# A change to a kernel

A Trainium2 kernel in raw Bass. Each change is traced through the code before it is run; then its result is given, and at the end why.

## The kernel

This version passes the check below. Parts that the changes do not touch are left out, as marked.

~~~python
from contextlib import ExitStack
import concourse.bass as bass
from concourse import mybir
P = 128
ALU = mybir.AluOpType
ACT = mybir.ActivationFunctionType
F32 = mybir.dt.float32
F32R = mybir.dt.float32r
BF16 = mybir.dt.bfloat16
# ... lines 10 to 15 stand in the diff
def sweep(eng, count, ring, low, high, body):
    first, end = 1 - low // ring, (count - high) // ring
    def written_out(i):
        body(i // ring, i % ring, lambda d: 0 <= i + d < count)
    for i in range(-high, first * ring):
        written_out(i)
    with eng.Fori(first, end) as j:
        for s in range(ring):
            body(j, s, lambda d: True)
    for i in range(end * ring, count - low):
        written_out(i)
def sage_kernel(nc, x_in, src_in, dst_in, weights, out):
    N, D = x_in.shape
    E = src_in.shape[0]
    K = D // P
    NODE_TILES = -(-N // P)
    LAST_ROWS = N - (NODE_TILES - 1) * P
    EDGE_TILES = -(-E // P)
    EDGES = EDGE_TILES * P
# ... lines 35 to 38 left out
    with ExitStack() as ctx:
        def sb(name, shape, dt):
            return ctx.enter_context(nc.sbuf_tensor(name, shape, dt))
        def sem(name):
            return ctx.enter_context(nc.semaphore(name))
        def sems(name, n):
            return [sem(f"{name}{i}") for i in range(n)]
        node_x = nc.dram_tensor("node_x", [NODE_TILES * P, D], F32).ap()
        edge_table = nc.dram_tensor("edge_table", [EDGES + 1, D], F32).ap()
        edge_records = nc.dram_tensor("edge_records", [EDGES, 4], F32).ap()
        bank = [ctx.enter_context(nc.psum_tensor(f"bank{i}", [P, 512], F32)) for i in range(8)]
# ... lines 50 to 57 left out
        ones = sb("ones", [P, P], F32)
        ident = sb("ident", [P, P], F32)
        below = sb("below", [P, P], F32)
        above = sb("above", [P, P], F32)
        upto = sb("upto", [P, P], F32)
# ... lines 63 to 68 stand in the diff
        lo_i = sb("lo_i", [P, EDGE_TILES], I32)
# ... lines 70 to 80 stand in the diff
        start = sb("start", [P, P], F32)
# ... lines 82 to 98 stand in the diff
        owner_f = sb("owner_f", [P, P], F32)
        owner_f2 = sb("owner_f2", [P, P], F32)
        owner = sb("owner", [P, P], I32)
        gathered = sb("gathered", [P, EDGE_RING, D], F32)
        gather_idx = sb("gather_idx", [P, EDGE_RING], I32)
        same = sb("same", [P, EDGE_RING, P], F32R)
# ... lines 105 to 114 left out
        x_tile = sb("x_tile", [P, NODE_RING, D], F32)
        residual = sb("residual", [P, NODE_RING, D], F32)
        owner_idx = sb("owner_idx", [P, NODE_RING], I32)
        edge_row = sb("edge_row", [P, NODE_RING, D], F32)
# ... lines 119 to 125 left out
        ln_mean = sb("ln_mean", [P, NODE_RING, 2], F32)
        ln_std = sb("ln_std", [P, NODE_RING], F32)
        ln_rstd = sb("ln_rstd", [P, NODE_RING], F32)
# ... lines 129 to 137 left out
        consts = sem("consts")
# ... lines 139 to 144 left out
        prep = sem("prep")
        prep_pe = sem("prep_pe")
        diag_done = sem("diag_done")
        row_done = sem("row_done")
        hot_t_done = sem("hot_t_done")
        hot2_done = sem("hot2_done")
        in_tile_done = sem("in_tile_done")
        table_copied = sem("table_copied")
# ... lines 153 to 159 stand in the diff
        sorted_ready = sem("sorted_ready")
        sdiag_done = sem("sdiag_done")
        srow_done = sem("srow_done")
        srow_copied = sem("srow_copied")
        owner_ready = sem("owner_ready")
        e_idx = sem("e_idx")
        e_gathered = sems("e_gathered", EDGE_RING)
        e_turned = sem("e_turned")
# ... lines 168 to 183 left out
        n_idx = sem("n_idx")
        n_gathered = sems("n_gathered", NODE_RING)
# ... lines 186 to 189 left out
        n_summed = sem("n_summed")
# ... lines 191 to 193 left out
        n_std = sem("n_std")
        n_rstd = sem("n_rstd")
        n_out = sem("n_out")
# ... lines 197 to 203 left out
        def reach(eng, s, value):
            if not isinstance(value, int) or value > 0:
                eng.wait_ge(s, value)
        class Phase:
            def __init__(self, l, count, ring):
                self.l, self.count, self.ring = l, count, ring
            def at(self, j, s, d):
                return j * self.ring + (s + d), (s + d) % self.ring, j + (s + d) // self.ring
            def tiles(self, t):
                return t + (self.l * self.count + 1)
            def slot(self, slot, turn):
                per_layer = -(-(self.count - slot) // self.ring)
                return turn * DMA + (self.l * per_layer + 1) * DMA
# ... lines 217 to 228 left out
        def _(sp):
# ... lines 230 to 257 left out
            sp.dma_start(src_i[0:EDGE_ROWS, :], src_in.rearrange("(p t) -> p t", t=EDGE_TILES)
                         ).then_inc(graph_loaded, DMA)
            load_weights(0, "plr")
            load_biases(0)
            for s in range(EDGE_RING):
                sp.wait_ge(scattered[s], DMA * EDGE_TILES // EDGE_RING)
            sp.dma_start(sorted_record[:], edge_records.rearrange("(t p) c -> p t c", p=P)
                         ).then_inc(sorted_loaded, DMA)
            for l in range(LAYERS):
# ... lines 267 to 269 left out
                sp.wait_ge(bias_done["l"], l + 1)
                sp.dma_start(edge_table[BIAS_ROW:BIAS_ROW + 1, :], bias["l"][0:1, :]
                             ).then_inc(bias_stored, DMA)
                ph = edges(l)
                def store_edges(j, s, alive):
                    t, slot, turn = ph.at(j, s, 0)
                    sp.wait_ge(e_out, ph.tiles(t))
                    sp.dma_start(edge_table[bass.ds(t * P, P), :], edge_out[:, slot, :]
                                 ).then_inc(e_stored[slot], DMA)
                sweep(sp, EDGE_TILES, EDGE_RING, 0, 0, store_edges)
                if l + 1 < LAYERS:
                    load_biases(l + 1)
                    load_weights(l + 1, "r")
                ph = nodes(l)
# ... lines 284 to 291 stand in the diff
                                     ).then_inc(n_loaded[slot], DMA)
                        if l == LAYERS - 1:
                            rows = P if not isinstance(t, int) or t < NODE_TILES - 1 else LAST_ROWS
                            if not isinstance(t, int) or t >= NODE_RING:
# ... lines 296 to 303 stand in the diff
                        sp.dma_start(target[bass.ds(t * P, rows), :], y[0:rows, slot, :]
# ... lines 305 to 311 stand in the diff
            def triangle(buf, compare, sign=1):
                nc.gpsimd.affine_select(out=buf[:], in_=ones[:], compare_op=compare, fill=0.0, base=0,
                                        pattern=[[sign, P]], channel_multiplier=-sign).then_inc(consts, 1)
            nc.gpsimd.memset(dst_i[:], PAD_NODE).then_inc(pads_done, 1)
            nc.gpsimd.memset(src_i[:], 0).then_inc(pads_done, 1)
            nc.gpsimd.memset(ones[:], 1.0).then_inc(memset_done, 1)
            pool.wait_ge(memset_done, 1)
            triangle(ident, ALU.is_equal)
            triangle(below, ALU.is_gt, -1)
            triangle(above, ALU.is_gt)
            triangle(upto, ALU.is_ge)
            nc.gpsimd.iota(column_no[:], pattern=[[1, P]], base=0, channel_multiplier=0,
                           allow_small_or_imprecise_dtypes=True).then_inc(consts, 1)
# ... lines 325 to 392 stand in the diff
                for k in range(K):
                    nc.tensor.matmul(psum, a_low[:, k, :], w_high[m][:, k, :], start=(k == 0), stop=False)
                    nc.tensor.matmul(psum, a_high[:, k, :], w_low[m][:, k, :], start=False, stop=False)
                    last = nc.tensor.matmul(psum, a_high[:, k, :], w_high[m][:, k, :],
                                            start=False, stop=(k == K - 1))
                return last
            def shift_product(m, of, l):
                pe.wait_ge(shift_done, l)
                pe.wait_ge(w_loaded[of], DMA * (l + 1))
                if l > 1:
                    pe.wait_ge(bias_done[m], l)
                for k in range(K):
# ... lines 405 to 411 stand in the diff
                nc.tensor.matmul(bank[0][:, 0:P], hot_lo_b[:, s, :], hot_hi_b[:, s, :],
                                 start=first, stop=last, skip_group_check=True)
                nc.tensor.matmul(bank[1][:, 0:P], hot_hi_b[:, s, :], hot_lo_b[:, s, :],
                                 start=first, stop=last, skip_group_check=True).then_inc(counted, 1)
# ... lines 416 to 422 left out
            pe.wait_ge(prep, 2)
            nc.tensor.matmul(bank[2][:, 0:P], above[:], table[:, 1, :], start=True, stop=True
                             ).then_inc(prep_pe, 1)
            nc.tensor.matmul(bank[3][:, 0:P], count_lh[:], above[:], start=True, stop=True
                             ).then_inc(prep_pe, 1)
            pe.wait_ge(prep, 6)
            nc.tensor.matmul(bank[4][:, 0:P], upto[:], count_lh[:], start=True, stop=False)
            nc.tensor.matmul(bank[4][:, 0:P], total_cols[:], above[:], start=False, stop=True
# ... lines 431 to 464 stand in the diff
            with pe.Fori(1, EDGE_TILES // EDGE_RING) as j:
                for s in range(EDGE_RING):
                    spread_tile(j, s, False)
            for l in range(LAYERS):
# ... lines 469 to 473 left out
                def edge_step(j, s, alive):
                    if alive(1):
# ... lines 476 to 478 left out
                        else:
                            pe.wait_ge(e_gathered[slot], ph.slot(slot, turn))
                        reach(pe, e_xt_low, ph.tiles(t - EDGE_RING))
                        for k in range(K):
                            last = nc.tensor.transpose(bank[slot][:, k * P:(k + 1) * P],
                                                       gathered[:, slot, k * P:(k + 1) * P], ident[:])
                        last.then_inc(e_turned, 1)
                    if alive(-2):
# ... lines 487 to 489 left out
                        split_product(bank[6 + slot][:], agg_high, agg_low, "l").then_inc(e_product, 1)
                    if alive(-1):
# ... lines 492 to 495 left out
                        for k in range(K):
# ... lines 497 to 499 left out
                            last = nc.tensor.matmul(bank[4 + slot][:, cols], h_high[:, cols],
# ... lines 501 to 514 left out
                def node_step(j, s, alive):
                    if alive(1):
# ... lines 517 to 522 left out
                        for k in range(K):
                            last = nc.tensor.transpose(bank[slot][:, k * P:(k + 1) * P],
                                                       x_tile[:, slot, k * P:(k + 1) * P], ident[:])
                        last.then_inc(n_turned, 1)
                    if alive(0):
                        t, slot, turn = ph.at(j, s, 0)
                        pe.wait_ge(n_xt_low, ph.tiles(t))
                        reach(pe, n_summed, ph.tiles(t - NODE_RING))
                        split_product(bank[3 + slot][:], xt_high[:, slot], xt_low[:, slot], "r"
                                      ).then_inc(n_product, 1)
# ... lines 533 to 539 stand in the diff
                    act.wait_ge(affine_loaded, 2 * DMA * l)
                    for k in range(K):
                        last = nc.scalar.activation(w_high[m][:, k, :], stage[m][:, k, :], ACT.Identity,
                                                    scale=gain[:, k:k + 1])
                else:
                    last = nc.scalar.activation(w_high[m][:], stage[m][:], ACT.Identity)
                last.then_inc(w_high_done[m], 1)
            high_of("p", 0)
            high_of("l", 0)
            def copy_table(t):
                act.wait_ge(table_added, t + 1)
                if not isinstance(t, int) or t > 0:
                    act.wait_ge(looked_up, t)
                nc.scalar.activation(table[:, 0, :], bank[5][:, 0:P], ACT.Identity).then_inc(table_copied, 1)
# ... lines 554 to 563 left out
            def in_std_of(t, base, slot):
                act.wait_ge(in_s_mean, t + (base + 1))
                nc.scalar.activation(in_std[:, slot:slot + 1], in_mean[:, slot, 1:2], ACT.Sqrt,
                                     bias=eps[:]).then_inc(in_s_std, 1)
            def in_norm(t, base, slot, buf):
                act.wait_ge(in_s_off, t + (base + 1))
                nc.scalar.activation(buf[:, slot, :], buf[:, slot, :], ACT.Identity,
                                     bias=in_off[:, slot:slot + 1], scale=in_rstd[:, slot:slot + 1]
                                     ).then_inc(in_s_done, 1)
            for l in range(LAYERS):
                if l:
                    act.wait_ge(n_product, NODE_TILES * l)
# ... lines 576 to 578 left out
                def edge_step(j, s, alive):
                    if l == 0 and alive(2):
                        t, slot, turn = ph.at(j, s, 2)
                        in_std_of(t, 0, slot)
                    if alive(1):
                        t, slot, turn = ph.at(j, s, 1)
                        act.wait_ge(e_turned, ph.tiles(t))
# ... lines 586 to 591 stand in the diff
                        reach(act, e_product, ph.tiles(t - 1))
                        nc.scalar.activation(agg_high[:], agg[:, slot], ACT.Identity).then_inc(e_agg_high, 1)
                    if alive(0):
                        t, slot, turn = ph.at(j, s, 0)
# ... lines 596 to 604 stand in the diff
                if l + 1 < LAYERS:
                    high_of("p", l + 1)
                    high_of("l", l + 1)
                ph = nodes(l)
                def node_step(j, s, alive):
# ... lines 610 to 612 left out
                    if alive(1):
# ... lines 614 to 616 left out
                        nc.scalar.activation(xt_high[:, slot].rearrange("p k m -> p (k m)"), bank[slot][:],
                                             turned_act).then_inc(n_xt_high, 1)
                    if l + 1 < LAYERS:
                        if alive(-1):
                            t, slot, turn = ph.at(j, s, -1)
# ... lines 622 to 639 stand in the diff
                if l and m != "l":
                    for k in range(K):
                        last = V.scalar_tensor_tensor(
                            out=w_low[m][:, k, :], in0=stage[m][:, k, :], scalar=gain[:, k:k + 1],
                            in1=w_high[m][:, k, :].bitcast(F32), op0=ALU.mult, op1=ALU.subtract)
                else:
                    last = V.tensor_tensor(w_low[m][:], stage[m][:], w_high[m][:].bitcast(F32), ALU.subtract)
                last.then_inc(w_low_done[m], 1)
            def shifted_bias(m, l):
                dve.wait_ge(bias_loaded[m], DMA * (l + 1))
# ... lines 650 to 655 left out
            dve.wait_ge(graph_loaded, 2 * DMA)
            V.tensor_scalar(hi_i[:], dst_i[:], 7, None, ALU.arith_shift_right).then_inc(digits, 1)
            V.tensor_scalar(lo_i[:], dst_i[:], 127, None, ALU.bitwise_and).then_inc(digits, 1)
            V.tensor_copy(dst_f[:], dst_i[:]).then_inc(digits, 1)
            dve.wait_ge(digits, 4)
            V.tensor_copy(hi_f[:], hi_i[:]).then_inc(digits, 1)
            V.tensor_copy(lo_f[:], lo_i[:]).then_inc(digits, 1)
# ... lines 663 to 676 left out
            V.tensor_copy(count_lh[:], bank[0][:, 0:P]).then_inc(prep, 1)
            V.tensor_copy(table[:, 1, :], bank[1][:, 0:P]).then_inc(prep, 1)
            dve.wait_ge(prep_pe, 2)
            dve.wait_ge(prep, 2)
            V.tensor_reduce(tile_start[:], bank[2][:, 0:P], mybir.AxisListType.X, ALU.add).then_inc(prep, 1)
            V.tensor_reduce(column_total[:], table[:, 1, :], mybir.AxisListType.X, ALU.add).then_inc(prep, 1)
            dve.wait_ge(prep, 4)
            V.tensor_scalar(start[:], bank[3][:, 0:P], tile_start[:], None, ALU.add).then_inc(prep, 1)
            V.tensor_scalar(total_cols[:], ones[:], column_total[:], None, ALU.mult).then_inc(prep, 1)
            dve.wait_ge(prep_pe, 3)
            V.tensor_scalar(has_edges[:], count_lh[:], 0.0, None, ALU.is_gt).then_inc(prep, 1)
            V.tensor_scalar(owner_f[:], bank[4][:, 0:P], -1.0 - BIAS_ROW, None, ALU.add).then_inc(prep, 1)
            dve.wait_ge(prep, 8)
# ... lines 690 to 758 stand in the diff
                dve.drain()
                V.bn_aggr(in_mean[:, slot, :], in_stats[:, slot, :]).then_inc(in_s_mean, 1)
            def in_scale(t, base, slot):
                dve.wait_ge(in_s_std, t + (base + 1))
                V.reciprocal(in_rstd[:, slot:slot + 1], in_std[:, slot:slot + 1]).then_inc(in_s_rstd, 1)
                dve.wait_ge(in_s_rstd, t + (base + 1))
                V.scalar_tensor_tensor(out=in_off[:, slot:slot + 1], in0=in_mean[:, slot, 0:1], scalar=-1.0,
                                       in1=in_rstd[:, slot:slot + 1], op0=ALU.mult, op1=ALU.mult
                                       ).then_inc(in_s_off, 1)
# ... lines 768 to 775 left out
            for l in range(LAYERS):
# ... lines 777 to 780 left out
                def edge_step(j, s, alive):
                    if l == 0 and alive(2):
                        t, slot, turn = ph.at(j, s, 2)
                        in_moments(t, 0, slot, gathered, e_gathered[slot], ph.slot(slot, turn))
                    if alive(0):
# ... lines 786 to 807 stand in the diff
                        dve.wait_ge(e_summed, ph.tiles(t))
                        if isinstance(t, int) and t == 0:
                            V.tensor_copy(agg[:, slot].rearrange("p k m -> p (k m)"), bank[4 + slot][:]
                                          ).then_inc(e_agg, 1)
                        else:
                            dve.wait_ge(e_agg, ph.tiles(t - 1))
                            dve.wait_ge(e_masks, ph.tiles(t))
                            for k in range(K):
                                last = V.scalar_tensor_tensor(
# ... lines 817 to 819 left out
                            last.then_inc(e_agg, 1)
# ... lines 821 to 823 left out
                    if alive(0):
                        t, slot, turn = ph.at(j, s, 0)
                        dve.wait_ge(e_projected, ph.tiles(t))
                        reach(dve, e_h_low, ph.tiles(t - 1))
                        V.tensor_tensor(h_pre[:], bank[2 + slot][:], bias["p"][:], ALU.add
                                        ).then_inc(e_h_pre, 1)
                        dve.wait_ge(e_h_high, ph.tiles(t))
# ... lines 831 to 839 stand in the diff
                    for k in range(K):
                        last = V.tensor_scalar(shift_cols[:, k, :], ones[:], shift[:, k:k + 1], None, ALU.mult)
                    last.then_inc(shift_done, 1)
# ... lines 843 to 846 left out
                def node_step(j, s, alive):
# ... lines 848 to 854 left out
                    if l + 1 < LAYERS and alive(-1):
                        t, slot, turn = ph.at(j, s, -1)
                        dve.wait_ge(n_relu, ph.tiles(t))
# ... lines 858 to 863 stand in the diff
                        dve.wait_ge(n_gathered[slot], ph.slot(slot, turn))
                        reach(dve, n_stored[slot], ph.slot(slot, turn - 1))
                        V.tensor_tensor(y[:, slot, :], bank[3 + slot][:], edge_row[:, slot, :], ALU.add
                                        ).then_inc(n_summed, 1)
                        if l == LAYERS - 1:
                            dve.wait_ge(n_summed, ph.tiles(t))
                            last_layer = Phase(0, NODE_TILES, NODE_RING)
# ... lines 871 to 886 stand in the diff
    import concourse.bacc as bacc
    from concourse.bass_utils import run_bass_kernel_spmd
    nc = bacc.Bacc("TRN2", target_bir_lowering=False, num_devices=1)
    arrays = {}
    def given(name, a):
        a = np.ascontiguousarray(a)
        arrays[name] = a
        return nc.dram_tensor(name, a.shape, mybir.dt.from_np(a.dtype), kind="ExternalInput").ap()
# ... lines 895 to 913 left out
~~~

## The check

Each version is built for the chip and then run in the instruction-level simulator with its race detector on. The run must end, and the outputs must be finite and agree with the reference within bounds. A version can fail by a data race, a semaphore race, a deadlock, NaN or inf, wrong values, a read of memory that it has not written, or a refusal by the build. The simulator fills memory that was never written with NaN and refuses most reads of bytes that still belong to an earlier tile.

## Change 1, to the kernel above

~~~diff
--- before.py
+++ after.py
@@ -10,6 +10,7 @@
 I32 = mybir.dt.int32
 EPS = 1e-5
 LAYERS = 3
+CONSTS = 12
 DMA = 16
 EDGE_RING = 2
 NODE_RING = 3
@@ -63,6 +64,9 @@
         column_no = sb("column_no", [P, P], F32)
         partition_no = sb("partition_no", [P, 1], F32)
         eps = sb("eps", [P, 1], F32)
+        ones_b = sb("ones_b", [P, P], BF16)
+        digit_b = sb("digit_b", [P, P], BF16)
+        ident_b = sb("ident_b", [P, P], BF16)
         dst_i = sb("dst_i", [P, EDGE_TILES], I32)
         src_i = sb("src_i", [P, EDGE_TILES], I32)
         hi_i = sb("hi_i", [P, EDGE_TILES], I32)
@@ -70,11 +74,10 @@
         dst_f = sb("dst_f", [P, EDGE_TILES], F32)
         hi_f = sb("hi_f", [P, EDGE_TILES], F32)
         lo_f = sb("lo_f", [P, EDGE_TILES], F32)
-        hot_hi = sb("hot_hi", [P, EDGE_RING, P], F32)
-        hot_lo = sb("hot_lo", [P, EDGE_RING, P], F32)
         hot_hi_b = sb("hot_hi_b", [P, EDGE_RING, P], BF16)
         hot_lo_b = sb("hot_lo_b", [P, EDGE_RING, P], BF16)
-        diag = sb("diag", [P, EDGE_RING, 2, P], F32)
+        diag_hi = sb("diag_hi", [P, EDGE_RING, P], BF16)
+        diag_lo = sb("diag_lo", [P, EDGE_RING, P], BF16)
         hot_t = sb("hot_t", [P, EDGE_RING, P], F32)
         count_lh = sb("count_lh", [P, P], F32)
         table = sb("table", [P, 2, P], F32)
@@ -82,17 +85,16 @@
         column_total = sb("column_total", [P, 1], F32)
         tile_start = sb("tile_start", [P, 1], F32)
         total_cols = sb("total_cols", [P, P], F32)
-        scratch = sb("scratch", [P, P], F32)
-        scratch2 = sb("scratch2", [P, P], F32)
+        unused = sb("unused", [P, 3, EDGE_RING, P], F32)
         rank_start = sb("rank_start", [P, EDGE_TILES], F32)
         rank_in_tile = sb("rank_in_tile", [P, EDGE_TILES], F32)
-        rank_f = sb("rank_f", [P, EDGE_TILES], F32)
         rank_i = sb("rank_i", [P, EDGE_TILES], I32)
         edge_count = sb("edge_count", [P, EDGE_TILES], F32)
         record = sb("record", [P, EDGE_TILES, 4], F32)
         scatter_rank = sb("scatter_rank", [P, EDGE_RING], I32)
         scatter_record = sb("scatter_record", [P, EDGE_RING, 4], F32)
         sorted_record = sb("sorted_record", [P, EDGE_TILES, 4], F32)
+        sorted_dst = sb("sorted_dst", [P, EDGE_TILES], F32)
         sorted_src = sb("sorted_src", [P, EDGE_TILES], I32)
         dst_row = sb("dst_row", [P, 1 + EDGES], F32)
         has_edges = sb("has_edges", [P, P], F32)
@@ -153,7 +155,8 @@
         table_added = sem("table_added")
         looked_up = sem("looked_up")
         rank_read = sem("rank_read")
-        records_ready = sem("records_ready")
+        ranked = sem("ranked")
+        sorted_dst_ready = sem("sorted_dst_ready")
         scatter_copied = sem("scatter_copied")
         scattered = sems("scattered", EDGE_RING)
         sorted_loaded = sem("sorted_loaded")
@@ -284,8 +287,8 @@
                 source = x_in if l == 0 else node_x
                 target = out if l == LAYERS - 1 else node_x
                 def move_nodes(j, s, alive):
-                    if alive(2):
-                        t, slot, turn = ph.at(j, s, 2)
+                    if alive(3):
+                        t, slot, turn = ph.at(j, s, 3)
                         rows = P if not isinstance(t, int) or t < NODE_TILES - 1 or l else LAST_ROWS
                         reach(sp, n_turned, ph.tiles(t - NODE_RING))
                         sp.dma_start(x_tile[0:rows, slot, :], source[bass.ds(t * P, rows), :]
@@ -296,8 +299,8 @@
                                 sp.wait_ge(n_out, ph.tiles(t - NODE_RING))
                             sp.dma_start(residual[0:rows, slot, :], x_in[bass.ds(t * P, rows), :]
                                          ).then_inc(n_residual[slot], DMA)
-                    if alive(-2):
-                        t, slot, turn = ph.at(j, s, -2)
+                    if alive(-1):
+                        t, slot, turn = ph.at(j, s, -1)
                         last = isinstance(t, int) and t == NODE_TILES - 1 and l == LAYERS - 1
                         rows = LAST_ROWS if last else P
                         sp.wait_ge(n_out, ph.tiles(t))
@@ -305,7 +308,7 @@
                                      ).then_inc(n_stored[slot], DMA)
                 if l:
                     all_nodes_stored(sp, l - 1)
-                sweep(sp, NODE_TILES, NODE_RING, -2, 2, move_nodes)
+                sweep(sp, NODE_TILES, NODE_RING, -1, 3, move_nodes)
             all_nodes_stored(sp, LAYERS - 1)
         @block.gpsimd
         def _(pool):
@@ -325,68 +328,83 @@
             nc.gpsimd.iota(partition_no[:], pattern=[[1, 1]], base=0, channel_multiplier=1,
                            allow_small_or_imprecise_dtypes=True).then_inc(consts, 1)
             nc.gpsimd.memset(eps[:], EPS).then_inc(consts, 1)
+            nc.gpsimd.memset(ones_b[:], 1.0).then_inc(consts, 1)
+            nc.gpsimd.memset(digit_b[:], float(P)).then_inc(consts, 1)
+            nc.gpsimd.memset(ident_b[:], 0.0).then_inc(memset_done, 1)
+            pool.wait_ge(memset_done, 2)
+            nc.gpsimd.affine_select(out=ident_b[:], in_=ident_b[:], compare_op=ALU.not_equal, fill=1.0, base=0,
+                                    pattern=[[1, P]], channel_multiplier=-1).then_inc(consts, 1)
             nc.gpsimd.memset(x_tile[:], 0.0).then_inc(consts, 1)
             nc.gpsimd.memset(residual[:], 0.0).then_inc(consts, 1)
-            pool.wait_ge(records_ready, 1)
-            def scatter(j, s, alive):
-                t = j * EDGE_RING + s
+            def indexed(count, ring, copy, issue):
+                copy(0, 0, 0, True)
+                groups = count // ring
+                for s in range(ring):
+                    copy((s + 1) // ring, (s + 1) % ring, s + 1, False)
+                    issue(0, s, s)
+                with pool.Fori(1, groups - 1) as j:
+                    for s in range(ring):
+                        copy(j + (s + 1) // ring, (s + 1) % ring, j * ring + (s + 1), False)
+                        issue(j, s, j * ring + s)
+                for t in range((groups - 1) * ring, count):
+                    if t + 1 < count:
+                        copy((t + 1) // ring, (t + 1) % ring, t + 1, False)
+                    else:
+                        copy(None, None, count, False)
+                    issue(t // ring, t % ring, t)
+            def copy_record(j, s, t, first):
+                if j is None:
+                    pool.wait_ge(scatter_copied, 2 * t)
+                    return
+                if not first:
+                    pool.wait_ge(scatter_copied, t * 2)
                 if not isinstance(j, int) or j > 0:
                     pool.wait_ge(scattered[s], j * DMA)
+                pool.wait_ge(ranked, t * 2 + 2)
                 nc.gpsimd.tensor_copy(scatter_rank[:, s:s + 1], rank_i[:, bass.ds(t, 1)]
                                       ).then_inc(scatter_copied, 1)
                 nc.gpsimd.tensor_copy(scatter_record[:, s, :], record[:, bass.ds(t, 1), :]
                                       .rearrange("p a c -> p (a c)")).then_inc(scatter_copied, 1)
-                pool.drain()
+            def scatter(j, s, t):
                 nc.gpsimd.indirect_dma_start(
                     out=edge_records, out_offset=bass.IndirectOffsetOnAxis(ap=scatter_rank[:, s:s + 1], axis=0),
                     in_=scatter_record[:, s, :], in_offset=None).then_inc(scattered[s], DMA)
-            for s in range(EDGE_RING):
-                scatter(0, s, None)
-            with pool.Fori(1, EDGE_TILES // EDGE_RING) as j:
-                for s in range(EDGE_RING):
-                    scatter(j, s, None)
+            indexed(EDGE_TILES, EDGE_RING, copy_record, scatter)
             pool.wait_ge(sorted_ready, 1)
             for l in range(LAYERS):
                 ph = edges(l)
                 if l:
                     all_nodes_stored(pool, l - 1)
-                def gather_sources(j, s, alive):
-                    t, slot, turn = ph.at(j, s, 0)
-                    reach(pool, e_turned, ph.tiles(t - EDGE_RING))
-                    nc.gpsimd.tensor_copy(gather_idx[:, slot:slot + 1], sorted_src[:, bass.ds(t, 1)]
-                                          ).then_inc(e_idx, 1)
-                    pool.drain()
+                def copy_index(ph, idx_copied, gathers, freed, idx_buf, table):
+                    def copy(j, s, t, first):
+                        if not first:
+                            pool.wait_ge(idx_copied, ph.tiles(t - 1))
+                            reach(pool, freed, ph.tiles(t - 1 - ph.ring))
+                        if j is None:
+                            return
+                        reach(pool, gathers[s], ph.slot(s, j - 1))
+                        nc.gpsimd.tensor_copy(idx_buf[:, s:s + 1], table[:, bass.ds(t, 1)]
+                                              ).then_inc(idx_copied, 1)
+                    return copy
+                def gather_sources(j, s, t):
                     nc.gpsimd.indirect_dma_start(
-                        out=gathered[:, slot, :], out_offset=None, in_=x_in if l == 0 else node_x,
-                        in_offset=bass.IndirectOffsetOnAxis(ap=gather_idx[:, slot:slot + 1], axis=0)
-                    ).then_inc(e_gathered[slot], DMA)
-                for s in range(EDGE_RING):
-                    gather_sources(0, s, None)
-                with pool.Fori(1, EDGE_TILES // EDGE_RING) as j:
-                    for s in range(EDGE_RING):
-                        gather_sources(j, s, None)
+                        out=gathered[:, s, :], out_offset=None, in_=x_in if l == 0 else node_x,
+                        in_offset=bass.IndirectOffsetOnAxis(ap=gather_idx[:, s:s + 1], axis=0)
+                    ).then_inc(e_gathered[s], DMA)
+                indexed(EDGE_TILES, EDGE_RING,
+                        copy_index(ph, e_idx, e_gathered, e_turned, gather_idx, sorted_src), gather_sources)
                 ph = nodes(l)
                 if l == 0:
                     pool.wait_ge(owner_ready, 1)
                 all_edge_rows_stored(pool, l)
                 pool.wait_ge(bias_stored, DMA * (l + 1))
-                def gather_edge_rows(j, s, alive):
-                    t, slot, turn = ph.at(j, s, 0)
-                    reach(pool, n_summed, ph.tiles(t - NODE_RING))
-                    nc.gpsimd.tensor_copy(owner_idx[:, slot:slot + 1], owner[:, bass.ds(t, 1)]
-                                          ).then_inc(n_idx, 1)
-                    pool.drain()
+                def gather_edge_rows(j, s, t):
                     nc.gpsimd.indirect_dma_start(
-                        out=edge_row[:, slot, :], out_offset=None, in_=edge_table,
-                        in_offset=bass.IndirectOffsetOnAxis(ap=owner_idx[:, slot:slot + 1], axis=0)
-                    ).then_inc(n_gathered[slot], DMA)
-                for s in range(NODE_RING):
-                    gather_edge_rows(0, s, None)
-                with pool.Fori(1, NODE_TILES // NODE_RING) as j:
-                    for s in range(NODE_RING):
-                        gather_edge_rows(j, s, None)
-                for t in range(NODE_TILES // NODE_RING * NODE_RING, NODE_TILES):
-                    gather_edge_rows(t // NODE_RING, t % NODE_RING, None)
+                        out=edge_row[:, s, :], out_offset=None, in_=edge_table,
+                        in_offset=bass.IndirectOffsetOnAxis(ap=owner_idx[:, s:s + 1], axis=0)
+                    ).then_inc(n_gathered[s], DMA)
+                indexed(NODE_TILES, NODE_RING,
+                        copy_index(ph, n_idx, n_gathered, n_summed, owner_idx, owner), gather_edge_rows)
         @block.tensor
         def _(pe):
             def split_product(psum, a_high, a_low, m):
@@ -405,7 +423,7 @@
                     last = nc.tensor.matmul(bank[6 if m == "p" else 7][:], shift_cols[:, k, :],
                                             stage[of][:, k, :], start=(k == 0), stop=(k == K - 1))
                 last.then_inc(bias_product[m], 1)
-            pe.wait_ge(consts, 9)
+            pe.wait_ge(consts, CONSTS)
             def count_tile(j, s, first, last):
                 t = j * EDGE_RING + s
                 pe.wait_ge(hot_done, t + 1)
@@ -431,34 +449,33 @@
                              ).then_inc(prep_pe, 1)
             nc.tensor.matmul(bank[5][:, 0:P], ident[:], start[:], start=True, stop=False,
                              skip_group_check=True).then_inc(table_added, 1)
-            def rank_tile(j, s, first):
-                t = j * EDGE_RING + s
-                pe.wait_ge(diag_done, t + 1)
-                if not first:
-                    pe.wait_ge(in_tile_done, t - 1)
-                nc.tensor.matmul(bank[s][:, 0:2 * P], ones[:], diag[:, s, :, :].rearrange("p a b -> p (a b)"),
-                                 start=True, stop=True).then_inc(row_done, 1)
-                pe.wait_ge(hot_t_done, t + 1)
-                pe.wait_ge(table_copied, t + 1)
-                if not first:
-                    pe.wait_ge(rank_read, t - 1)
-                nc.tensor.matmul(bank[2 + s][:, 0:2 * P], hot_t[:, s, :],
-                                 table[:].rearrange("p a b -> p (a b)"), start=True, stop=True
-                                 ).then_inc(looked_up, 1)
-                pe.wait_ge(hot2_done, t + 1)
-                nc.tensor.matmul(bank[5][:, 0:P], hot_hi_b[:, s, :], hot_lo_b[:, s, :], start=False,
-                                 stop=False, skip_group_check=True).then_inc(table_added, 1)
-            for s in range(EDGE_RING):
-                rank_tile(0, s, True)
-            with pe.Fori(1, EDGE_TILES // EDGE_RING) as j:
-                for s in range(EDGE_RING):
-                    rank_tile(j, s, False)
+            def rank_step(j, s, alive):
+                if alive(1):
+                    t, slot = j * EDGE_RING + (s + 1), (s + 1) % EDGE_RING
+                    pe.wait_ge(diag_done, t + 1)
+                    reach(pe, in_tile_done, t - 1)
+                    nc.tensor.matmul(bank[slot][:, 0:P], ones_b[:], diag_lo[:, slot, :], start=True, stop=False)
+                    nc.tensor.matmul(bank[slot][:, 0:P], digit_b[:], diag_hi[:, slot, :], start=False, stop=True)
+                    nc.tensor.matmul(bank[slot][:, P:2 * P], ones_b[:], diag_hi[:, slot, :], start=True,
+                                     stop=True).then_inc(row_done, 1)
+                if alive(0):
+                    t, slot = j * EDGE_RING + s, s
+                    pe.wait_ge(hot_t_done, t + 1)
+                    pe.wait_ge(table_copied, t + 1)
+                    reach(pe, rank_read, t - 1)
+                    nc.tensor.matmul(bank[2 + slot][:, 0:2 * P], hot_t[:, slot, :],
+                                     table[:].rearrange("p a b -> p (a b)"), start=True, stop=True
+                                     ).then_inc(looked_up, 1)
+                    nc.tensor.matmul(bank[5][:, 0:P], hot_hi_b[:, slot, :], hot_lo_b[:, slot, :], start=False,
+                                     stop=False, skip_group_check=True).then_inc(table_added, 1)
+            sweep(pe, EDGE_TILES, EDGE_RING, 0, 1, rank_step)
             def spread_tile(j, s, first):
                 t = j * EDGE_RING + s
                 pe.wait_ge(sdiag_done, t + 1)
                 if not first:
                     pe.wait_ge(srow_copied, t - 1)
-                nc.tensor.matmul(bank[6 + s][:, 0:P], ones[:], diag[:, s, 0, :], start=True, stop=True
+                nc.tensor.matmul(bank[6 + s][:, 0:P], ones_b[:], diag_lo[:, s, :], start=True, stop=False)
+                nc.tensor.matmul(bank[6 + s][:, 0:P], digit_b[:], diag_hi[:, s, :], start=False, stop=True
                                  ).then_inc(srow_done, 1)
             for s in range(EDGE_RING):
                 spread_tile(0, s, True)
@@ -533,7 +550,7 @@
                 sweep(pe, NODE_TILES, NODE_RING, 0, 1, node_step)
         @block.scalar
         def _(act):
-            act.wait_ge(consts, 9)
+            act.wait_ge(consts, CONSTS)
             def high_of(m, l):
                 act.wait_ge(w_loaded[m], DMA * (l + 1))
                 if l and m != "l":
@@ -586,6 +603,9 @@
                         reach(act, e_projected, ph.tiles(t - EDGE_RING))
                         nc.scalar.activation(xt_high[:, slot].rearrange("p k m -> p (k m)"), bank[slot][:],
                                              turned_act).then_inc(e_xt_high, 1)
+                    if l == 0 and alive(2):
+                        t, slot, turn = ph.at(j, s, 2)
+                        in_norm(t, 0, slot, gathered)
                     if alive(-1):
                         t, slot, turn = ph.at(j, s, -1)
                         act.wait_ge(e_agg, ph.tiles(t))
@@ -596,9 +616,6 @@
                         act.wait_ge(e_h_pre, ph.tiles(t))
                         reach(act, e_summed, ph.tiles(t - 1))
                         nc.scalar.activation(h_high[:], h_pre[:], ACT.Relu).then_inc(e_h_high, 1)
-                    if l == 0 and alive(2):
-                        t, slot, turn = ph.at(j, s, 2)
-                        in_norm(t, 0, slot, gathered)
                 sweep(act, EDGE_TILES, EDGE_RING, -1, 2 if l == 0 else 1, edge_step)
                 act.wait_ge(e_projected, EDGE_TILES * (l + 1))
                 act.wait_ge(e_product, EDGE_TILES * (l + 1))
@@ -622,18 +639,18 @@
                             act.wait_ge(n_mean, ph.tiles(t))
                             nc.scalar.activation(ln_std[:, slot:slot + 1], ln_mean[:, slot, 1:2], ACT.Sqrt,
                                                  bias=eps[:]).then_inc(n_std, 1)
+                        if l == 0 and alive(2):
+                            t, slot, turn = ph.at(j, s, 2)
+                            in_norm(t, EDGE_TILES, slot, x_tile)
                         if alive(0):
                             t, slot, turn = ph.at(j, s, 0)
                             act.wait_ge(n_summed, ph.tiles(t))
                             nc.scalar.activation(y[:, slot, :], y[:, slot, :], ACT.Relu).then_inc(n_relu, 1)
-                    if l == 0 and alive(2):
-                        t, slot, turn = ph.at(j, s, 2)
-                        in_norm(t, EDGE_TILES, slot, x_tile)
                 sweep(act, NODE_TILES, NODE_RING, -1 if l + 1 < LAYERS else 0, 2 if l == 0 else 1, node_step)
         @block.vector
         def _(dve):
             V = nc.vector
-            dve.wait_ge(consts, 9)
+            dve.wait_ge(consts, CONSTS)
             V.memset(dst_row[:, 0:1], -1.0).then_inc(digits, 1)
             def low_of(m, l):
                 dve.wait_ge(w_high_done[m], l + 1)
@@ -690,69 +707,74 @@
             V.tensor_tensor(owner_f2[:], owner_f[:], has_edges[:], ALU.mult).then_inc(prep, 1)
             dve.wait_ge(prep, 9)
             V.tensor_scalar(owner[:], owner_f2[:], float(BIAS_ROW), None, ALU.add).then_inc(owner_ready, 1)
-            def rank(j, s, first):
-                t = j * EDGE_RING + s
-                col = bass.ds(t, 1)
-                if not first:
-                    dve.wait_ge(row_done, t - 1)
-                    dve.wait_ge(table_added, t)
-                    dve.wait_ge(rank_read, t - 1)
-                V.tensor_scalar(diag[:, s, 0, :], ident[:], dst_f[:, col], None, ALU.mult)
-                V.tensor_scalar(diag[:, s, 1, :], ident[:], hi_f[:, col], None, ALU.mult).then_inc(diag_done, 1)
-                V.tensor_scalar(hot_hi_b[:, s, :], column_no[:], hi_f[:, col], None, ALU.is_equal)
-                V.tensor_scalar(hot_lo_b[:, s, :], column_no[:], lo_f[:, col], None, ALU.is_equal)
-                V.tensor_scalar(hot_lo[:, s, :], column_no[:], lo_f[:, col], None, ALU.is_equal
-                                ).then_inc(hot2_done, 1)
-                dve.wait_ge(row_done, t + 1)
-                if not first:
-                    dve.wait_ge(looked_up, t - 1)
-                V.tensor_scalar(hot_t[:, s, :], bank[s][:, P:2 * P], partition_no[:], None, ALU.is_equal
-                                ).then_inc(hot_t_done, 1)
-                V.scalar_tensor_tensor(out=scratch[:], in0=bank[s][:, 0:P], scalar=dst_f[:, col],
-                                       in1=below[:], op0=ALU.is_equal, op1=ALU.mult,
-                                       accum_out=rank_in_tile[:, col]).then_inc(in_tile_done, 1)
-                dve.wait_ge(looked_up, t + 1)
-                dve.wait_ge(hot2_done, t + 1)
-                dve.wait_ge(in_tile_done, t + 1)
-                V.scalar_tensor_tensor(out=scratch[:], in0=bank[2 + s][:, 0:P], scalar=1.0,
-                                       in1=hot_lo[:, s, :], op0=ALU.mult, op1=ALU.mult,
-                                       accum_out=rank_start[:, col])
-                V.scalar_tensor_tensor(out=scratch2[:], in0=bank[2 + s][:, P:2 * P], scalar=1.0,
-                                       in1=hot_lo[:, s, :], op0=ALU.mult, op1=ALU.mult,
-                                       accum_out=edge_count[:, col]).then_inc(rank_read, 1)
-            for s in range(EDGE_RING):
-                rank(0, s, True)
-            with dve.Fori(1, EDGE_TILES // EDGE_RING) as j:
-                for s in range(EDGE_RING):
-                    rank(j, s, False)
-            dve.wait_ge(rank_read, EDGE_TILES)
-            V.tensor_tensor(rank_f[:], rank_start[:], rank_in_tile[:], ALU.add).then_inc(prep, 1)
-            V.memset(record[:], 0.0).then_inc(prep, 1)
-            dve.wait_ge(prep, 11)
-            V.tensor_copy(rank_i[:], rank_f[:]).then_inc(prep, 1)
             V.tensor_copy(record[:, :, 0], src_i[:]).then_inc(prep, 1)
-            V.tensor_copy(record[:, :, 1], dst_f[:]).then_inc(prep, 1)
-            V.reciprocal(record[:, :, 2], edge_count[:]).then_inc(prep, 1)
-            dve.wait_ge(prep, 15)
-            V.tensor_copy(scratch[:, 0:1], scratch2[:, 0:1]).then_inc(records_ready, 1)
+            V.tensor_copy(record[:, :, 1], hi_f[:]).then_inc(prep, 1)
+            V.tensor_copy(record[:, :, 2], lo_f[:]).then_inc(prep, 1)
+            dve.wait_ge(prep, 12)
+            def rank_step(j, s, alive):
+                if alive(2):
+                    t, slot = j * EDGE_RING + (s + 2), s
+                    reach(dve, row_done, t - 1)
+                    V.tensor_scalar(diag_hi[:, slot, :], ident_b[:], hi_f[:, bass.ds(t, 1)], None, ALU.mult)
+                    V.tensor_scalar(diag_lo[:, slot, :], ident_b[:], lo_f[:, bass.ds(t, 1)], None, ALU.mult
+                                    ).then_inc(diag_done, 1)
+                if alive(1):
+                    t, slot = j * EDGE_RING + (s + 1), (s + 1) % EDGE_RING
+                    col = bass.ds(t, 1)
+                    reach(dve, table_added, t)
+                    reach(dve, rank_read, t - 1)
+                    V.tensor_scalar(hot_hi_b[:, slot, :], column_no[:], hi_f[:, col], None, ALU.is_equal)
+                    V.tensor_scalar(hot_lo_b[:, slot, :], column_no[:], lo_f[:, col], None, ALU.is_equal
+                                    ).then_inc(hot2_done, 1)
+                    dve.wait_ge(row_done, t + 1)
+                    V.tensor_scalar(hot_t[:, slot, :], bank[slot][:, P:2 * P], partition_no[:], None,
+                                    ALU.is_equal).then_inc(hot_t_done, 1)
+                    V.scalar_tensor_tensor(out=unused[:, 0, slot, :], in0=bank[slot][:, 0:P], scalar=dst_f[:, col],
+                                           in1=below[:], op0=ALU.is_equal, op1=ALU.mult,
+                                           accum_out=rank_in_tile[:, col]).then_inc(in_tile_done, 1)
+                if alive(0):
+                    t, slot = j * EDGE_RING + s, s
+                    col = bass.ds(t, 1)
+                    dve.wait_ge(looked_up, t + 1)
+                    dve.wait_ge(hot2_done, t + 1)
+                    dve.wait_ge(in_tile_done, t + 1)
+                    V.scalar_tensor_tensor(out=unused[:, 1, slot, :], in0=bank[2 + slot][:, 0:P], scalar=1.0,
+                                           in1=hot_lo_b[:, slot, :], op0=ALU.mult, op1=ALU.mult,
+                                           accum_out=rank_start[:, col])
+                    V.scalar_tensor_tensor(out=unused[:, 2, slot, :], in0=bank[2 + slot][:, P:2 * P], scalar=1.0,
+                                           in1=hot_lo_b[:, slot, :], op0=ALU.mult, op1=ALU.mult,
+                                           accum_out=edge_count[:, col]).then_inc(rank_read, 1)
+                    dve.wait_ge(rank_read, t + 1)
+                    V.tensor_tensor(rank_i[:, col], rank_start[:, col], rank_in_tile[:, col], ALU.add
+                                    ).then_inc(ranked, 1)
+                    V.reciprocal(record[:, col, 3:4].rearrange("p a c -> p (a c)"), edge_count[:, col]
+                                 ).then_inc(ranked, 1)
+            sweep(dve, EDGE_TILES, EDGE_RING, 0, 2, rank_step)
             for m in "pl":
                 low_of(m, 0)
                 shifted_bias(m, 0)
             dve.wait_ge(sorted_loaded, DMA)
             V.tensor_copy(sorted_src[:], sorted_record[:, :, 0]).then_inc(sorted_ready, 1)
+            V.scalar_tensor_tensor(out=sorted_dst[:], in0=sorted_record[:, :, 1], scalar=float(P),
+                                   in1=sorted_record[:, :, 2], op0=ALU.mult, op1=ALU.add
+                                   ).then_inc(sorted_dst_ready, 1)
             def spread(j, s, first):
                 t = j * EDGE_RING + s
                 if not first:
                     dve.wait_ge(srow_done, t - 1)
-                V.tensor_scalar(diag[:, s, 0, :], ident[:],
-                                sorted_record[:, bass.ds(t, 1), 1:2].rearrange("p a c -> p (a c)"), None,
-                                ALU.mult).then_inc(sdiag_done, 1)
+                for buf, digit in ((diag_hi, 1), (diag_lo, 2)):
+                    last = V.tensor_scalar(
+                        buf[:, s, :], ident_b[:],
+                        sorted_record[:, bass.ds(t, 1), digit:digit + 1].rearrange("p a c -> p (a c)"),
+                        None, ALU.mult)
+                last.then_inc(sdiag_done, 1)
             for s in range(EDGE_RING):
                 spread(0, s, True)
             with dve.Fori(1, EDGE_TILES // EDGE_RING) as j:
                 for s in range(EDGE_RING):
                     spread(j, s, False)
             dve.wait_ge(srow_copied, EDGE_TILES)
+            dve.wait_ge(sorted_dst_ready, 1)
             def in_moments(t, base, slot, buf, loaded, value):
                 dve.wait_ge(loaded, value)
                 V.bn_stats(in_stats[:, slot, :], buf[:, slot, :]).then_inc(in_s_stats, 1)
@@ -786,22 +808,23 @@
                         t, slot, turn = ph.at(j, s, 0)
                         reach(dve, e_summed, ph.tiles(t - EDGE_RING))
                         row = dst_row[:, bass.ds(t * P + 1, P)]
-                        V.tensor_scalar(same[:, slot, :], row,
-                                        sorted_record[:, bass.ds(t, 1), 1:2].rearrange("p a c -> p (a c)"),
-                                        None, ALU.is_equal)
+                        V.tensor_scalar(same[:, slot, :], row, sorted_dst[:, bass.ds(t, 1)], None, ALU.is_equal)
                         V.tensor_scalar(carries[:, slot, :], row, dst_row[:, bass.ds(t * P, 1)], None,
                                         ALU.is_equal).then_inc(e_masks, 1)
                     if alive(1):
                         t, slot, turn = ph.at(j, s, 1)
                         dve.wait_ge(e_xt_high, ph.tiles(t))
                         xt_low_of(l, slot).then_inc(e_xt_low, 1)
+                    if l == 0 and alive(2):
+                        t, slot, turn = ph.at(j, s, 2)
+                        in_scale(t, 0, slot)
                     if alive(-2):
                         t, slot, turn = ph.at(j, s, -2)
                         dve.wait_ge(e_product, ph.tiles(t))
                         reach(dve, e_stored[slot], ph.slot(slot, turn - 1))
                         V.scalar_tensor_tensor(
                             out=edge_out[:, slot, :], in0=bank[6 + slot][:],
-                            scalar=sorted_record[:, bass.ds(t, 1), 2:3].rearrange("p a c -> p (a c)"),
+                            scalar=sorted_record[:, bass.ds(t, 1), 3:4].rearrange("p a c -> p (a c)"),
                             in1=bias["l"][:], op0=ALU.mult, op1=ALU.add).then_inc(e_out, 1)
                     if alive(-1):
                         t, slot, turn = ph.at(j, s, -1)
@@ -831,9 +854,6 @@
                         V.scalar_tensor_tensor(out=h_low[:], in0=h_pre[:], scalar=0.0,
                                                in1=h_high[:].bitcast(F32), op0=ALU.max, op1=ALU.subtract
                                                ).then_inc(e_h_low, 1)
-                    if l == 0 and alive(2):
-                        t, slot, turn = ph.at(j, s, 2)
-                        in_scale(t, 0, slot)
                 sweep(dve, EDGE_TILES, EDGE_RING, -2, 2 if l == 0 else 1, edge_step)
                 if l + 1 < LAYERS:
                     dve.wait_ge(affine_loaded, 2 * DMA * (l + 1))
@@ -858,6 +878,16 @@
                         V.bn_stats(ln_stats[:, slot, :], y[:, slot, :]).then_inc(n_stats, 1)
                         dve.drain()
                         V.bn_aggr(ln_mean[:, slot, :], ln_stats[:, slot, :]).then_inc(n_mean, 1)
+                    if l == 0 and alive(2):
+                        t, slot, turn = ph.at(j, s, 2)
+                        in_scale(t, EDGE_TILES, slot)
+                    if l + 1 < LAYERS and alive(-1):
+                        t, slot, turn = ph.at(j, s, -1)
+                        dve.wait_ge(n_std, ph.tiles(t))
+                        V.reciprocal(ln_rstd[:, slot:slot + 1], ln_std[:, slot:slot + 1]).then_inc(n_rstd, 1)
+                        dve.wait_ge(n_rstd, ph.tiles(t))
+                        V.tensor_scalar(y[:, slot, :], y[:, slot, :], ln_mean[:, slot, 0:1],
+                                        ln_rstd[:, slot:slot + 1], ALU.subtract, ALU.mult).then_inc(n_out, 1)
                     if alive(0):
                         t, slot, turn = ph.at(j, s, 0)
                         dve.wait_ge(n_product, ph.tiles(t))
@@ -871,16 +901,6 @@
                             dve.wait_ge(n_residual[slot], last_layer.slot(slot, turn))
                             V.tensor_tensor(y[:, slot, :], y[:, slot, :], residual[:, slot, :], ALU.add
                                             ).then_inc(n_out, 1)
-                    if l + 1 < LAYERS and alive(-1):
-                        t, slot, turn = ph.at(j, s, -1)
-                        dve.wait_ge(n_std, ph.tiles(t))
-                        V.reciprocal(ln_rstd[:, slot:slot + 1], ln_std[:, slot:slot + 1]).then_inc(n_rstd, 1)
-                        dve.wait_ge(n_rstd, ph.tiles(t))
-                        V.tensor_scalar(y[:, slot, :], y[:, slot, :], ln_mean[:, slot, 0:1],
-                                        ln_rstd[:, slot:slot + 1], ALU.subtract, ALU.mult).then_inc(n_out, 1)
-                    if l == 0 and alive(2):
-                        t, slot, turn = ph.at(j, s, 2)
-                        in_scale(t, EDGE_TILES, slot)
                 sweep(dve, NODE_TILES, NODE_RING, -1 if l + 1 < LAYERS else 0, 2 if l == 0 else 1, node_step)
 def kernel(**inputs):
     import numpy as np
~~~

### Trace

1. The diff in order.
 - CONSTS = 12.
 - New bf16 `ones_b`, `digit_b`, `ident_b`. `hot_hi`/`hot_lo` are removed, and `diag` is split into bf16 `diag_hi`/`diag_lo`.
 - `scratch*` becomes `unused`; `sorted_dst` is added; `ranked` and `sorted_dst_ready` replace `records_ready`.
 - SP node sweep moves from (-2, 2) to (-1, 3).
 - Pool gets constants and `indexed` loops without drains.
 - PE gets a skewed `rank_step` and a two-digit `spread_tile`.
 - ACT: `in_norm` moves earlier.
 - DVE gets the record columns, `rank_step`, `sorted_dst`, `spread`, and moves of `in_scale` and the LN tail.

2. Constants. Four triangles, two iotas, `eps`, `ones_b`, `digit_b`, `ident_b`, `x_tile` and `residual` give 4+2+1+3+2 = 12, matching CONSTS. `ident_b` is zeroed with `memset_done` going to 2, waited for, then `not_equal` keeps 0 off the diagonal and fills 1.0 on it. Closed.

3. Space. Removed: 2048 (hot) + 2048 (diag) + 1024 (scratch) bytes plus `rank_f`. Added: 768 + 1024 + 3072 bytes plus `sorted_dst`. No growth.

4. `prep`. `owner_f2` makes 9 and the three record copies make 12, waited as 12. Columns 0, 1 and 2 are written there and column 3 by the reciprocal, so the removed memset leaves no unwritten column.

5. Row values. `ones_b` × `diag_lo` plus 128 × `diag_hi` gives 128·hi + lo. Digits below 128 are exact in bf16 and products accumulate in fp32. The third matmul's `start=True` in the same bank clears the written bits, not the data (the Trainium skill's PSUM page), and columns 0:P are already stopped. Does the compare with `dst_f` still hold? Yes, it is the same integer.

6. DVE `rank_step` sweep(0, 2), with EDGE_TILES even as the passing loops need. i=-2: diag tile 0. i=-1: diag 1, hot tile 0. i=0: diag 2 needs `row_done` 1; hot 1 needs `table_added` 1; then read tile 0. PE sweep(0, 1): i=-1 rows tile 0; i=0 rows tile 1, then looks up tile 0 (`hot_t_done` 1, `table_copied` 1).
 Middle trip i: DVE needs `row_done` i+2, which PE gives in its step i after `diag_done` i+2 (DVE step i-1) and `in_tile_done` i (DVE step i-2). Then `looked_up` i+1 from PE step i needs `hot_t_done` i+1 (DVE step i-1). Last trips drop only the ahead parts. No cycle.

7. The removed `looked_up, t - 1` wait: can `hot_t[slot]` be overwritten while PE reads it? `table_added` t counts the initial 1 plus tiles 0..t-2. Tile t-2's add is issued after its lookup, and matmuls complete in program order (TensorE page). Closed. `hot_hi_b` is covered by the same count. The removed PE `hot2_done` wait is covered by `hot_t_done`, raised by a later instruction of the strict FIFO VectorE queue.

8. Banks. Row tile t rewrites bank t%2 after `in_tile_done` t-1, meaning tile t-2 was read. Lookup rewrites bank 2+t%2 after `rank_read` t-1. DVE meanwhile reads the other bank. Bank 5 is still gated by `table_copied`.

9. Same-engine reads on DVE: `rank_start`, `edge_count` and `rank_in_tile` are read after waits on `rank_read` t+1 and `in_tile_done` t+1. `unused` has its own plane per writer and slot, and reuse lies behind those same waits. The rank sum is cast to int32 from whole numbers.

10. Pool scatter. copy(0) waits `ranked` 2; copy(1) waits `scatter_copied` 2, then issue 0; copy(2) waits `scatter_copied` 4 and `scattered[0]` 16, `ranked` 6, then issue 1. Inside the loop copy(t) needs the scatter of t-2, already issued. The last call waits 2·EDGE_TILES, then issues. The semaphore wait replaces the drain. `ranked` 2t+2 covers both `rank_i` and column 3; DVE's later columns are disjoint bytes.

11. Pool gathers. copy(t) waits index copy t-1, frees the destination of tile t-1 through `tiles(t-1-ring)`, and waits gather `slot(s, j-1)` before rewriting the index. At j=0, l=1 that is per_layer·16, all of the prior layer; at j=1, l=0 it is 16, already issued. The None call performs the last two waits. `ph` is passed in, so there is no late binding.

12. Spread. `diag_*` is rewritten after DVE saw the last `row_done`; the `srow_done` increment sits on the second matmul, which follows the first. `sorted_dst` is rec1·128+rec2, read after its semaphore wait. The reciprocal is now read from 3:4, consistently with the writer.

13. SP sweep(-1, 3). first = 2, end = (count-3)//3. Load t=i+3 waits `n_turned` of tile i, given in PE step i-1, which needs only stores already issued. In the last layer the residual load waits `n_out` of tile i before storing i-1. Does that close a cycle? DVE's sum of tile i needs the store of i-3, and SP stored i-2 in the previous trip. No cycle.

14. Last partial tile: in the Fori, t is no int and rows = P. The largest t there is end·3+2. If count is a multiple of 3 this is count-1, and a short last tile would be over-read. N is not printed. The passing kernel's printed remainder loop over `NODE_TILES // NODE_RING * NODE_RING` is at least written for a count that is no multiple; for a remainder of 1 or 2 the last tile falls in the int tail. This stays an open risk.

15. The memset of `x_tile` before SP's loads: SP waits for `scattered`, whose DMAs follow Pool copies issued after the memsets. Ordered.

16. Edge order. DVE `in_scale(i+2)` needs `in_std(i+2)`, first in ACT's step. ACT `in_norm(i+2)` needs only `in_scale`, now before DVE's waits on `e_product` and `e_h_high`. Matched on both engines.

17. Node order. ACT does std(i-1), `in_norm(i+2)`, relu(i); DVE does moments, `in_scale`, then the `n_std` wait, then the sum. `n_std` of i-1 needs `n_mean`, given earlier in the same DVE step. No cycle; `y` slots stay gated by `n_stored`.

18. Forecast. No fault is certain. The riskiest new access is Pool's undrained index reuse, closed by `reach(pool, gathers[s], ph.slot(s, j - 1))` and the `idx_copied` wait. What remains is the tile-count remainder of step 14 and unseen readers of the old record columns. A pass is expected.

Verdict before the run: it passes the check (chance of passing: 85 in 100).

### Result

The version passed the check.

## Why change 1 passed

A near version failed with a data race:

~~~text
RaceCondition: Single-core race (core 0)
WRITE(scratch) without proper synchronization with prior op WRITE(scratch) which is DVE instruction #107, but this WRITE is only synchronized with DVE instructions through #103.
[cut]
~~~

From that version to this one:

~~~diff
--- before.py
+++ after.py
@@ -86,6 +86,5 @@
         tile_start = sb("tile_start", [P, 1], F32)
         total_cols = sb("total_cols", [P, P], F32)
-        scratch = sb("scratch", [P, P], F32)
-        scratch2 = sb("scratch2", [P, P], F32)
+        unused = sb("unused", [P, 3, EDGE_RING, P], F32)
         rank_start = sb("rank_start", [P, EDGE_TILES], F32)
         rank_in_tile = sb("rank_in_tile", [P, EDGE_TILES], F32)
@@ -731,5 +730,5 @@
                     V.tensor_scalar(hot_t[:, slot, :], bank[slot][:, P:2 * P], partition_no[:], None,
                                     ALU.is_equal).then_inc(hot_t_done, 1)
-                    V.scalar_tensor_tensor(out=scratch[:], in0=bank[slot][:, 0:P], scalar=dst_f[:, col],
+                    V.scalar_tensor_tensor(out=unused[:, 0, slot, :], in0=bank[slot][:, 0:P], scalar=dst_f[:, col],
                                            in1=below[:], op0=ALU.is_equal, op1=ALU.mult,
                                            accum_out=rank_in_tile[:, col]).then_inc(in_tile_done, 1)
@@ -740,8 +739,8 @@
                     dve.wait_ge(hot2_done, t + 1)
                     dve.wait_ge(in_tile_done, t + 1)
-                    V.scalar_tensor_tensor(out=scratch[:], in0=bank[2 + slot][:, 0:P], scalar=1.0,
+                    V.scalar_tensor_tensor(out=unused[:, 1, slot, :], in0=bank[2 + slot][:, 0:P], scalar=1.0,
                                            in1=hot_lo_b[:, slot, :], op0=ALU.mult, op1=ALU.mult,
                                            accum_out=rank_start[:, col])
-                    V.scalar_tensor_tensor(out=scratch2[:], in0=bank[2 + slot][:, P:2 * P], scalar=1.0,
+                    V.scalar_tensor_tensor(out=unused[:, 2, slot, :], in0=bank[2 + slot][:, P:2 * P], scalar=1.0,
                                            in1=hot_lo_b[:, slot, :], op0=ALU.mult, op1=ALU.mult,
                                            accum_out=edge_count[:, col]).then_inc(rank_read, 1)
~~~

The easiest place to break was the discarded full-width output of the three accumulating instructions in DVE `rank_step`. The skew issues the in-tile compare of tile 1 before the lookup reads of tile 0, with no wait between compares 0 and 1 on `in_tile_done`. The only link is `row_done` 2, which PE raises after `diag_done` 2. DVE raised that before compare 0.

The near version wrote `scratch[:]` in both compares. Its message says prior write #107, synchronized through #103. From the `diag_lo` write of tile 1 (likely #103), two hot writes and `hot_t` follow, then compare 0 (likely #107). That fits the 0/1 pair. The next overlap, compare 1 against the `rank_start` write, had only `in_tile_done` 1 and was open too (not run).

`unused[:, 0, slot, :]` puts compares 0 and 1 in different bytes. Compare 2 reuses compare 0's plane after the lookup part of tile 0 waited `in_tile_done` 1. Planes 1 and 2 recur two tiles later, behind `dve.wait_ge(rank_read, t + 1)`. The old `rank` waited for its own tile's compare before touching `scratch` again. Its wait on `row_done` t+1 covered the previous tile's `scratch` write, because DVE raised `diag_done` t+1 after that write.

The deciding rule fits the message: a same-engine overwrite on DVE needs a wait or an explicit drain, and queue order does not count.

On a chip. No chip run of this version is shown, and a pass in the simulator leaves that open.

The trace in hindsight. The forecast was right. Step 9 decided it: "`unused` has its own plane per writer and slot, and reuse lies behind those same waits". That is the true protection, though no trip was run there and step 18 ranked the Pool index reuse above it. Recounted: 12 constants; 5120 bytes out and 4864 in, `rank_f` and `sorted_dst` cancelling; `table_added` t covers tiles 0 to t-2. Step 14's doubt rested on the unprinted N. The pass suggests that this input does not have both a count divisible by 3 and a short last tile; other sizes are not run. Step 18's doubt about unseen readers of the old record columns is settled for this input.

To carry over. When a loop on one engine is skewed so that tile t+1's early part is issued before tile t's late part, check every shared throwaway output for a wait that covers the previous writer, since the old waits now reach one tile short. Separate planes per writer and slot need such a wait only at the next reuse.
